# A change to a kernel

A Trainium2 kernel in Tile for eight cores. Each change is traced through the code before it is run; then its result is given, and at the end why.

## The inputs

From the reference program:

~~~python
kernel_name = 'mk_seq_preln_d1_jaxref_r4_509993'
~~~

The reference program's inputs, by name, type and shape, before any split over the cores:

~~~text
L0_attn_x: bfloat16 [4, 1024, 256]
L0_attn_qkv_w: bfloat16 [768, 256]
L0_attn_qkv_b: bfloat16 [768]
L0_attn_proj_w: bfloat16 [256, 256]
L0_attn_proj_b: bfloat16 [256]
L0_ffn_centroids: bfloat16 [8, 256]
L0_ffn_ln_g: bfloat16 [8, 256]
L0_ffn_ln_b: bfloat16 [8, 256]
L0_ffn_w1: bfloat16 [8, 1024, 256]
L0_ffn_b1: bfloat16 [8, 1024]
L0_ffn_w2: bfloat16 [8, 256, 1024]
L0_ffn_b2: bfloat16 [8, 256]
~~~

## The kernel

This version passes the check below. Parts that the changes do not touch are left out, as marked.

~~~python
import contextlib
import numpy as np
import concourse.bass as bass
import concourse.tile as tile
from concourse import mybir
from concourse.kernels.custom_comms.mesh import tile_mesh_allgather_device
from concourse.libnrt import PhysicalAddress, get_dma_mask_from_physical, logical_to_physical_core_id
BF = mybir.dt.bfloat16
F32 = mybir.dt.float32
I16 = mybir.dt.int16
I32 = mybir.dt.int32
ACTF = mybir.ActivationFunctionType
OP = mybir.AluOpType
AX = mybir.AxisListType
P = 128
D = 256
H = 16
S = 1024
Q = 512
E = 8
F = 1024
C = 64
WCOLS = 4360
# ... lines 24 to 29 stand in the diff
def input_shard_spec():
    return {
        "L0_attn_x": (("core_a", "core_b"), None, None),
        "L0_ffn_w1": (SHARD, None, None),
        "L0_ffn_w2": (SHARD, None, None),
        "L0_ffn_b1": (SHARD, None),
        "L0_ffn_b2": (SHARD, None),
        "L0_ffn_ln_g": (SHARD, None),
        "L0_ffn_ln_b": (SHARD, None),
    }
def _tables():
    import ml_dtypes
    bf = ml_dtypes.bfloat16
    half = 8
    freqs = 1.0 / 10000.0 ** (np.arange(half, dtype=np.float64) / half)
    pos = np.arange(S, dtype=np.float64)
    ang = pos[:, None] * freqs[None, :]
    row = np.zeros((32, S))
    row[0:8] = np.cos(ang).T
    row[8:16] = np.cos(ang).T
    row[16:24] = np.sin(ang).T
    row[24:32] = np.sin(ang).T
    csk = np.tile(row, (4, 1))
    r = np.arange(P)[:, None]
    c = np.arange(64)[None, :]
    capq = np.stack([
        np.concatenate([np.where(r <= 2 * c + p, 1.0, 0.0), csk[:, p::2], 2.0 * r + p], axis=1) for p in range(2)
# ... lines 57 to 80 left out
    slots = np.tile((np.arange(E)[:, None] * 256 + np.arange(C)[None, :]).reshape(1, -1), (P, 1)).astype(np.int16)
    return dict(csk=csk.astype(bf), capq=capq.astype(bf), consta=consta, constb=constb, slots=slots)
def kernel(tc: tile.TileContext, ins: dict, outs: list) -> None:
# ... lines 84 to 90 left out
    with contextlib.ExitStack() as es:
        cp = es.enter_context(tc.sbuf_pool(name="const", bufs=1))
        wk = es.enter_context(tc.sbuf_pool(name="work", bufs=2))
        pp = es.enter_context(tc.sbuf_pool(name="pexp", bufs=4))
        psS = es.enter_context(tc.psum_pool(name="psS", bufs=2))
        psO = es.enter_context(tc.psum_pool(name="psO", bufs=1))
        psM = es.enter_context(tc.psum_pool(name="psM", bufs=3))
        def sb(shape, dt, name, pool=cp, **kw):
            kw.setdefault("tag", name)
            return pool.tile(shape, dt, name=name, **kw)
        def M(shape=(P, 512), dt=F32):
            return psM.tile(list(shape), dt, name="M")
# ... lines 103 to 108 left out
        xk = sb([P, 8, D], BF, "xk")
        xv = x[0].rearrange("(t p) d -> p t d", p=P)
        nc.sync.dma_start(out=xk[:, 0:4, :], in_=xv[:, 0:4, :])
        wq = sb([P, 6, D], BF, "wq")
# ... lines 113 to 119 left out
        w1n = sb([P, 8, D], BF, "w1n")
        nc.scalar.dma_start(out=w1n[:], in_=ins["L0_ffn_w1"][0].rearrange("(t p) d -> p t d", p=P))
        gb = sb([2, D], BF, "gb")
# ... lines 123 to 126 left out
        csk = sb([P, S], BF, "csk")
        nc.sync.dma_start(out=csk[:, 0:512], in_=T["csk"][:, 0:512])
        capq = sb([P, 64 + Q + 1], BF, "capq")
        nc.sync.dma_start(out=capq[:], in_=T["capq"][bass.ds(par, 1)].rearrange("o p c -> p (o c)"))
        cap, csq = capq[:, 0:64], capq[:, 64:64 + Q]
        nc.sync.dma_start(out=wq[:, 4:6, :], in_=wqv[:, 4:6, :])
        vb = sb([P, D], BF, "vb")
        nc.sync.dma_start(out=vb[:], in_=ins["L0_attn_qkv_b"][512:768].partition_broadcast(P))
        nc.sync.dma_start(out=xk[:, 4:8, :], in_=xv[:, 4:8, :])
        w2n = sb([P, 2, F], BF, "w2n")
        nc.sync.dma_start(out=w2n[:], in_=ins["L0_ffn_w2"][0].rearrange("(t p) d -> p t d", p=P))
        nc.sync.dma_start(out=csk[:, 512:1024], in_=T["csk"][:, 512:1024])
        b2o = sb([P, D], BF, "b2o")
        nc.sync.dma_start(out=b2o[:], in_=ins["L0_ffn_b2"][0].partition_broadcast(P))
        cb = sb([P, 436], BF, "cb")
        nc.sync.dma_start(out=cb[:], in_=T["constb"][:, :])
        upper, ones, row0 = cb[:, 0:128], cb[:, 128:256], cb[:, 256:384]
        lsel, off, ioe = cb[:, 384:388], cb[:, 388:404], cb[:, 404:420]
        pw = sb([P, 2, D], BF, "pw")
        nc.sync.dma_start(out=pw[:], in_=ins["L0_attn_proj_w"].rearrange("(t p) d -> p t d", p=P))
        cen = sb([E, D], BF, "cen")
        nc.sync.dma_start(out=cen[:], in_=ins["L0_ffn_centroids"][:, :])
        xq = sb([P, 4, D], BF, "xq")
        nc.sync.dma_start(
            out=xq[:].unsqueeze(2),
            in_=x[0].rearrange("(t p two) d -> p t two d", t=4, p=P, two=2)[:, :, bass.ds(par, 1), :],
        )
        pb = sb([P, D], BF, "pb")
        nc.sync.dma_start(out=pb[:], in_=ins["L0_attn_proj_b"][:].partition_broadcast(P))
        pbr = sb([2, P], BF, "pbr")
        nc.sync.dma_start(out=pbr[:], in_=ins["L0_attn_proj_b"].rearrange("(t p) -> t p", p=P))
        slots = sb([P, 512], I16, "slots")
        nc.sync.dma_start(out=slots[:], in_=T["slots"][:, :])
        v32 = sb([P, 8, H, 32], BF, "v32")
        xT = sb([P, 2, S], BF, "xT")
        xh = sb([P, 8, D], BF, "xh")
        mv = sb([P, 8, 2], F32, "mv")
        wT = sb([P, 2, 2, 512], BF, "wT")
        bT = sb([P, 6], BF, "bT")
        bias = sb([P, 2, 4], F32, "bias")
        k32 = sb([P, 4, S], BF, "k32")
# ... lines 168 to 175 stand in the diff
        b1T = sb([P, 8], F32, "b1T")
        b1p = sb([P, 8], BF, "b1p")
        attnT = sb([P, 2, Q], BF, "attnT")
        an = sb([P, 4, 2, P], BF, "an")
        projT = sb([P, 2, 272], BF, "projT")
        ptd = [sb([P, 2, 512], BF, "ptd%d" % i) for i in range(5)]
        ptx = [sb([P, 2, 512], BF, "ptx%d" % i, tag=t) for i, t in enumerate(("hat", "cep", "fin"))]
        pty = sb([P, 2, 2, 512], BF, "pty", tag="xg")
        ptda = [t[:] for t in ptd + ptx] + [pty[:, 0], pty[:, 1]]
        ptd = [t[:] for t in ptd]
        xqT = sb([P, 2, Q], BF, "xqT")
        cT = sb([P, 2, 16], BF, "cT")
        pbT = sb([P, 2], BF, "pbT")
        mv2 = sb([P, 4, 2], F32, "mv2")
        hat = sb([P, 4, D], BF, "hat")
        base = sb([P, 4, D], F32, "base", tag="xk")
        alpha = sb([P, 4], F32, "alpha")
        oh = sb([P, 4, 8], BF, "oh")
        pos = sb([P, 4], F32, "pos")
        sel = sb([P, 4, 512], BF, "sel", tag="w1n")
        selT = sb([P, 2, 4, 256], BF, "selT", tag="xh")
        xg = sb([P, 2, 2, 512], BF, "xg")
        ysb = sb([P, 2, 4, D], BF, "ysb", tag="w1r")
        cep = sb([P, 4, D], BF, "cep")
        fin = sb([P, 2, 512], BF, "fin")
        allf = sb([P, 8, 2, 512], BF, "allf")
        EN = mybir.EngineType
        def keep(n):
            ps = M()
            for _ in range(n):
                nc.tensor.matmul(out=ps[:], lhsT=zero[:, 0:P], rhs=zero[:, 0:1].to_broadcast([P, 512]), start=True, stop=True)
        def A(kind, shape):
            pool = {"S": psS, "O": psO, "M": psM}[kind]
# ... lines 209 to 219 left out
        def ln_xh(hf):
            r = lnr[hf]
            for tt in range(4):
                t = 4 * hf + tt
                nc.vector.tensor_scalar(out=xh[:, t, :], in0=xk[:, t, :], scalar1=mv[:, t, 0:1],
                                        scalar2=r[:, tt:tt + 1], op0=OP.subtract, op1=OP.mult)
        def ln_T(hf, d):
# ... lines 227 to 230 left out
            if d == 1 and hf == 0:
                nc.scalar.copy(out=xT[:, d, hf * 512:(hf + 1) * 512], in_=ps[:])
            else:
                nc.vector.tensor_copy(out=xT[:, d, hf * 512:(hf + 1) * 512], in_=ps[:])
        def qkw(qk):
            ps2 = psS.tile([P, 2, 512], F32, name="S")
            for d in range(2):
                for rt in range(2):
                    nc.tensor.matmul(out=ps2[:, d, rt * 256:(rt + 1) * 256],
                                     lhsT=wq[:, 2 * qk + rt, d * P:(d + 1) * P], rhs=perm, start=True, stop=True)
            nc.scalar.copy(out=wT[:, :, qk, :], in_=ps2[:])
        def qkbias():
# ... lines 243 to 246 left out
            for qk in range(2):
                for g in range(4):
                    nc.tensor.matmul(out=ps[:, qk * 4 + g:qk * 4 + g + 1], lhsT=perm[:, (g % 2) * P:(g % 2 + 1) * P],
                                     rhs=bT[:, 2 * qk + g // 2:2 * qk + g // 2 + 1], start=True, stop=True)
            nc.vector.tensor_copy(out=bias[:].rearrange("p a b -> p (a b)"), in_=ps[:])
        qtmp = {}
        def do_k(hf, g):
# ... lines 254 to 257 left out
            nc.vector.scalar_tensor_tensor(out=k32[:, g, hf * 512:(hf + 1) * 512], in0=ps[:],
                                           scalar=bias[:, 1, g:g + 1], in1=csk[:, hf * 512:(hf + 1) * 512],
                                           op0=OP.add, op1=OP.mult)
        def do_q(hf, g):
            ps = M((P, 2, 256))
            for d in range(2):
                nc.tensor.matmul(out=ps[:, 0, :], lhsT=wT[:, d, 0, g * P:(g + 1) * P],
                                 rhs=xT[:, d, hf * 512:(hf + 1) * 512][:, bass.ds(parq, 256, 2)],
                                 start=(d == 0), stop=(d == 1))
            qt = wk.tile([P, 256], BF, name="qt")
            nc.vector.scalar_tensor_tensor(out=qt[:], in0=ps[:, 0, :], scalar=bias[:, 0, g:g + 1],
                                           in1=csq[:, hf * 256:(hf + 1) * 256], op0=OP.add, op1=OP.mult)
            qtmp[hf, g] = (ps, qt)
        def do_qdup(hf, g):
            ps, qt = qtmp.pop((hf, g))
            nc.tensor.matmul(out=ps[:, 1, :], lhsT=dup, rhs=qt[:], start=True, stop=True)
            if hf == 0 and g >= 2:
                nc.scalar.copy(out=q32[:, g, hf * 256:(hf + 1) * 256], in_=ps[:, 1, :])
# ... lines 276 to 282 left out
        def wv():
            ps = M((P, 2, D), BF)
            for d in range(2):
                for rt in range(2):
                    nc.tensor.transpose(out=ps[:, d, rt * P:(rt + 1) * P], in_=wq[:, 4 + rt, d * P:(d + 1) * P],
                                        identity=ident)
            nc.scalar.copy(out=wvT[:], in_=ps[:])
        def do_v(k2):
            ps = M((P, 2, D))
            for i in range(2):
                kt = 2 * k2 + i
                for d in range(2):
                    nc.tensor.matmul(out=ps[:, i, :], lhsT=xT[:, d, kt * P:(kt + 1) * P], rhs=wvT[:, d, :],
                                     start=(d == 0), stop=(d == 1))
            nc.vector.tensor_tensor(out=v32[:, 2 * k2:2 * k2 + 2, :, 0:16],
                                    in0=ps[:].rearrange("p i (h r) -> p i h r", r=16),
                                    in1=vb[:].rearrange("p (h r) -> p h r", r=16).unsqueeze(1).to_broadcast(
                                        [P, 2, H, 16]), op=OP.add)
        def w_small():
            ps = M((P, 12), BF)
            for d in range(2):
                nc.tensor.transpose(out=ps[:, 2 * d:2 * d + 2], in_=gb[:, d * P:(d + 1) * P], identity=ident[0:2, 0:2])
            nc.tensor.transpose(out=ps[:, 4:12], in_=b1o[:], identity=ident[0:8, 0:8])
            nc.vector.tensor_copy(out=gbT[:].rearrange("p a b -> p (a b)"), in_=ps[:, 0:4])
            nc.vector.tensor_copy(out=lnbT[:], in_=ps[:, 0:4].rearrange("p (a b) -> p a b", b=2)[:, :, 1])
            nc.vector.tensor_copy(out=b1T[:], in_=ps[:, 4:12])
        def do_w(i):
            ps = M((P, 8, P), BF)
            pf = ps[:].rearrange("p a b -> p (a b)")
            if i < 2:
# ... lines 313 to 341 stand in the diff
            res = []
            o = 0
            for kt in (2 * m + 1, 2 * m):
                c0 = max(0, 64 * kt - 256 * hf)
                res.append((kt, c0, 256 - c0, o))
                o += 256 - c0
            return res, o
        stiles = {}
        def do_s(u):
            with tc.high_priority():
                do_s_(u)
        def do_e(u):
            with tc.high_priority():
                do_e_(u)
        def do_s_(u):
            hf, g, m, pr = u
            res, W = widths(hf, m)
            ps = psS.tile([P, 2, 512], F32, name="S")
            if hf == 0 and u != (0, 0, 0, 0):
                nc.tensor.matmul(out=ps[:, 0, :], lhsT=zero[:, 0:P], rhs=zero[:, 0:1].to_broadcast([P, 512]),
                                 start=True, stop=True)
            for kt, c0, w, o in res:
                for jj in range(2):
                    j = 2 * pr + jj
                    if hf == 1:
                        nc.tensor.matmul(out=ps[:, jj, o:o + w], lhsT=k32[:, g, kt * P:(kt + 1) * P],
                                         rhs=q32m[g // 2][:, g % 2, j, c0:256], start=True, stop=True)
                        continue
# ... lines 370 to 374 left out
        def do_e_(u):
            hf, g, m, pr = u
            res, W = widths(hf, m)
            ps = stiles.pop(u)
            if 2 * m >= 4 * hf:
                ring = ptd if hf else ptda
                pt = ring[len(ptiles_used) % len(ring)]
                ptiles_used.append(u)
# ... lines 383 to 387 left out
            if o:
                w1 = res[0][2]
                v = pt[:, :, 64:64 + 2 * w1].rearrange("p j (b c) -> p j b c", b=2)[:, :, :, 0:64]
                eng = nc.vector if pr == 1 or (hf, g, m) == (1, 3, 3) else nc.gpsimd
                eng.tensor_tensor(out=v, in0=v,
                                  in1=cap.unsqueeze(1).unsqueeze(1).to_broadcast([P, 2, 2, 64]), op=OP.mult)
            ptiles[u] = pt
        otiles = {}
        def do_pv(hf, g, m):
            res, W = widths(hf, m)
# ... lines 398 to 401 left out
            pts = [ptiles.pop((hf, g, m, pr)) for pr in range(2)]
            last = (hf, g, m) == (1, 3, 3)
            for _ in range(2 * last):
                nc.tensor.matmul(out=ob[:], lhsT=zero[:, 0:P], rhs=zero[:, 0:1].to_broadcast([P, 512]), start=False,
# ... lines 406 to 416 left out
            for _ in range(3 * last):
                nc.tensor.matmul(out=ob[:, 136:512], lhsT=zero[:, 0:P], rhs=zero[:, 0:1].to_broadcast([P, 376]),
                                 start=False, stop=True, skip_group_check=True)
        def norm_a(hf, g):
            o_ = otiles.pop((hf, g))[:, 0:2 * 4 * 17].rearrange("p (q j r) -> p q j r", q=2, j=4)
            rl = wk.tile([P, 2, 4], F32, name="rl")
            nc.vector.reciprocal(out=rl[:], in_=o_[:, :, :, 16])
            nc.vector.tensor_tensor(
                out=an[:, 2 * hf:2 * hf + 2, g // 2, (g % 2) * 64:(g % 2) * 64 + 64].rearrange(
                    "p q (j r) -> p q j r", r=16),
                in0=o_[:, :, :, 0:16], in1=rl[:].unsqueeze(3).to_broadcast([P, 2, 4, 16]), op=OP.mult)
        def norm_t(hf, c):
# ... lines 429 to 432 left out
        chl = sb([E, 2, D], BF, "chl")
        def prep_0():
            sm = sb([E, 1], F32, "sm")
            nc.scalar.activation(out=chl[:, 1, :], in_=cen[:], func=ACTF.Copy, accum_out=sm[:])
            nc.gpsimd.tensor_scalar(out=sm[:], in0=sm[:], scalar1=1.0 / D, scalar2=None, op0=OP.mult)
            cc_ = sb([E, D], F32, "cc_")
# ... lines 439 to 441 left out
        def prep_T(dt):
# ... lines 443 to 446 left out
        def prep_c():
# ... lines 448 to 455 left out
        def prep_cw():
# ... lines 457 to 464 left out
        def prep_x(d):
# ... lines 466 to 471 left out
        def proj_pre(t, exact=False):
            hf, i = t // 2, t % 2
            if i == 0:
                x2t[hf] = A("S" if exact else "M", (P, 2, 256))
                aft[hf] = A("S" if exact else "M", (P, 5, 8))
                nc.tensor.matmul(out=aft[hf][:, 2:4, :], lhsT=ident, rhs=off.rearrange("p (t e) -> p t e", e=8),
                                 start=True, stop=False, skip_group_check=True)
            ps, af = x2t[hf][:, i, :], aft[hf][:, i, :]
            nc.tensor.matmul(out=ps, lhsT=ident, rhs=xq[:, t, :], start=(i == 0), stop=False, skip_group_check=True)
            nc.tensor.matmul(out=ps, lhsT=row0, rhs=pb[:], start=False, stop=False, skip_group_check=True)
            for d in range(2):
                for k in range(2):
                    nc.tensor.matmul(out=af, lhsT=xqT[:, d, t * P:(t + 1) * P], rhs=cT[:, d, 8 * k:8 * k + 8],
                                     start=False, stop=False, skip_group_check=True)
                for k in range(2):
                    nc.tensor.matmul(out=af, lhsT=pbT[:, d:d + 1].to_broadcast([P, P]),
                                     rhs=cT[:, d, 8 * k:8 * k + 8], start=False, stop=False, skip_group_check=True)
        def proj_g(t, g):
# ... lines 490 to 498 left out
        def gate_a(hf):
# ... lines 500 to 503 left out
            for i, t in enumerate(ts):
                nc.vector.scalar_tensor_tensor(out=sc[:, i, :], in0=aft[hf][:, i, :], scalar=mx[:, i:i + 1],
                                               in1=iv[:, i, :], op0=OP.is_ge, op1=OP.mult)
# ... lines 507 to 509 left out
            nc.vector.tensor_tensor(out=o2, in0=iv, in1=fi[:].unsqueeze(2).to_broadcast([P, 2, 8]), op=OP.is_equal)
            gt[hf] = mx
        def gate_s(hf):
            ts = [2 * hf, 2 * hf + 1]
            sts = []
            for t in ts:
                st = wk.tile([P, 6], F32, name="st")
                nc.vector.bn_stats(out=st[:], in_=x2t[hf][:, t % 2, :])
                sts.append(st)
# ... lines 519 to 522 left out
            nc.vector.tensor_scalar(out=rh[:, 0:2], in0=var, scalar1=1.0 + EPS, scalar2=EPS * EPS, op0=OP.mult,
# ... lines 524 to 527 left out
            nc.gpsimd.tensor_tensor(out=nm[:], in0=mv2[:, 2 * hf:2 * hf + 2, 0], in1=rh[:, 0:2], op=OP.mult)
            nc.gpsimd.tensor_scalar(out=nm[:], in0=nm[:], scalar1=-1.0, scalar2=None, op0=OP.mult)
            rr = rh[:, 2:4]
            mr = wk.tile([P, 2], F32, name="mr")
            nc.gpsimd.tensor_tensor(out=mr[:], in0=mv2[:, 2 * hf:2 * hf + 2, 0], in1=rr, op=OP.mult)
# ... lines 533 to 535 left out
            nc.gpsimd.tensor_tensor(out=th[:], in0=gt.pop(hf)[:], in1=rr, op=OP.mult)
            gt["rh", hf] = rh, nm
            gt["base", hf] = r1, mr, th
        def gate_rank(hf):
# ... lines 540 to 545 left out
        def gate_sel(hf):
            ts = [2 * hf, 2 * hf + 1]
            o2 = oh[:, 2 * hf:2 * hf + 2, :]
            rk = gt.pop(("rk", hf))
            p8 = wk.tile([P, 2, 8], F32, name="p8")
            nc.vector.tensor_tensor(out=p8[:], in0=rk, in1=o2, op=OP.mult)
# ... lines 552 to 555 left out
        def gate_hat(hf):
            rh, nm = gt.pop(("rh", hf))
            t = 2 * hf
            nc.vector.tensor_scalar(out=hat[:, t, :], in0=x2t[hf][:, t % 2, :], scalar1=mv2[:, t, 0:1],
                                    scalar2=rh[:, 0:1], op0=OP.subtract, op1=OP.mult)
            nc.scalar.activation(out=hat[:, t + 1, :], in_=x2t[hf][:, 1, :], func=ACTF.Identity,
                                 bias=nm[:, 1:2], scale=rh[:, 1:2])
        def gate_base(hf):
            r1, mr, th = gt.pop(("base", hf))
            for i, t in enumerate((2 * hf, 2 * hf + 1)):
                nc.vector.tensor_scalar(out=base[:, t, :], in0=x2t[hf][:, i, :], scalar1=r1[:, i:i + 1],
                                        scalar2=mr[:, i:i + 1], op0=OP.mult, op1=OP.subtract)
            nc.scalar.activation(out=th[:], in_=th[:], func=ACTF.Tanh, scale=0.5)
            nc.gpsimd.tensor_scalar(out=alpha[:, 2 * hf:2 * hf + 2], in0=th[:], scalar1=0.5, scalar2=0.5, op0=OP.mult,
                                    op1=OP.add)
        def gate_all(hf):
            gate_a(hf)
            gate_s(hf)
            gate_rank(hf)
            gate_sel(hf)
            gate_hat(hf)
            gate_base(hf)
        def gather_mm(hf, d, kind="M"):
            ps = A(kind, (P, 512))
            for i in range(2):
                t = 2 * hf + i
                nc.tensor.matmul(out=ps[:], lhsT=hat[:, t, d * P:(d + 1) * P], rhs=sel[:, t, :],
                                 start=(i == 0), stop=(i == 1))
            gt["g", hf, d] = ps
        def gather_ev(hf, d):
            ps = gt.pop(("g", hf, d))
            if hf == 1 and d == 1:
                nc.scalar.copy(out=xg[:, hf, d, :], in_=ps[:])
            else:
                nc.vector.tensor_copy(out=xg[:, hf, d, :], in_=ps[:])
        def gather(hf, d):
            gather_mm(hf, d)
            gather_ev(hf, d)
        def mkselT(hf):
            ps = psM.tile([P, 4, 256], BF, name="M")
            for pr in range(4):
                for i in range(2):
                    nc.tensor.transpose(out=ps[:, pr, i * P:(i + 1) * P],
                                        in_=sel[:, 2 * hf + i, pr * P:(pr + 1) * P], identity=ident)
            if hf == 1:
                nc.scalar.copy(out=selT[:, hf], in_=ps[:])
            else:
                nc.vector.tensor_copy(out=selT[:, hf], in_=ps[:])
        hts = {}
        def ffn1_mm(hf, e, kind="M"):
            ps = A(kind, (P, 8, C))
# ... lines 607 to 620 stand in the diff
            ffn1_ev(hf, e)
        def ffn2_mm(hf, pr, kind="M"):
            ps = A(kind, (P, D))
            h2 = [hts.pop((hf, 2 * pr + i)) for i in range(2)]
# ... lines 625 to 631 stand in the diff
            ps = gt.pop(("y", hf, pr))
            nc.vector.tensor_tensor(out=ysb[:, hf, pr, :], in0=ps[:], in1=cep[:, pr, :], op=OP.add)
        def ffn2(hf, pr, kind="M"):
# ... lines 635 to 641 stand in the diff
        def comb_mm(hf, pr):
            if pr == 0:
                cps[hf] = [M((P, D)) for _ in range(2)]
            for i in range(2):
                nc.tensor.matmul(out=cps[hf][i][:], lhsT=selT[:, hf, pr, i * P:(i + 1) * P], rhs=ysb[:, hf, pr, :],
                                 start=(pr == 0), stop=(pr == 3))
        def comb_ev(hf):
            for i in range(2):
                t = 2 * hf + i
                nc.vector.scalar_tensor_tensor(out=fin[:, hf, i * D:(i + 1) * D], in0=cps[hf][i][:],
                                               scalar=alpha[:, t:t + 1], in1=base[:, t, :], op0=OP.mult, op1=OP.add)
        ov = out.rearrange("b (t q two) d -> b q two t d", t=4, q=P, two=2)
        def store(hf, cs):
            for c in cs:
                src = fin[:, hf, :] if c == 0 else allf[:, c, hf, :]
                nc.sync.dma_start(out=ov[c // 2][:, c % 2, 2 * hf:2 * hf + 2, :],
                                  in_=src.rearrange("p (t d) -> p t d", t=2))
        flags = {}
        atf = sb([P, 1], F32, "atf")
        asc = sb([P, 1], F32, "asc")
        gr = sb([P, 2], F32, "gr")
        def gram(qk):
            ps = M((P, 4, 32))
            for g in range(4):
                for j in range(4):
                    for d in range(2):
                        w = wT[:, d, qk, g * P + 32 * j:g * P + 32 * j + 32]
# ... lines 669 to 673 left out
            nc.gpsimd.tensor_tensor(out=b2[:], in0=bias[:, qk, :], in1=bias[:, qk, :], op=OP.mult)
            nc.gpsimd.tensor_tensor(out=rs[:], in0=rs[:], in1=b2[:], op=OP.add)
            nc.vector.tensor_reduce(out=gr[:, qk:qk + 1], in_=rs[:], axis=AX.X, op=OP.max)
        def gram_flag():
# ... lines 678 to 680 left out
            for qk in range(2):
                nc.tensor.matmul(out=ps[:, qk, :], lhsT=g16[:, qk:qk + 1].to_broadcast([P, P]), rhs=ident, start=True,
# ... lines 683 to 685 left out
            nc.vector.tensor_tensor(out=atf[:], in0=m2[:, 0:1], in1=m2[:, 1:2], op=OP.mult)
            nc.vector.tensor_scalar(out=asc[:], in0=atf[:], scalar1=SAFE, scalar2=0.25, op0=OP.is_le, op1=OP.mult)
        def check_mm(hf):
# ... lines 689 to 691 left out
        def check(hf):
# ... lines 693 to 699 left out
        def exact_attn(hf):
# ... lines 701 to 706 left out
            sx = sb([P, S], F32, "sx", tag="xT")
            px = sb([P, S], BF, "px", tag="csk")
            pT = sb([P, 8, P], BF, "pT", tag="wT")
            mk = sb([P, S], F32, "mk", tag="w2n")
# ... lines 711 to 715 left out
            with tc.For_i(0, 2) as t:
                q0 = t * P + hf * 256
                nc.gpsimd.iota(mk[:], pattern=[[1, S]], base=0, channel_multiplier=0,
                               allow_small_or_imprecise_dtypes=True)
                nc.vector.tensor_scalar(out=mk[:], in0=mk[:], scalar1=qlim[:, bass.ds(t, 1)], scalar2=-4e9,
                                        op0=OP.is_gt, op1=OP.mult)
                with tc.For_i(0, 16) as h:
                    nc.vector.tensor_scalar(out=qx[:].unsqueeze(1), in0=q32[:, bass.ds(h // 4, 1), bass.ds(q0, P)],
                                            scalar1=hm[:, bass.ds(h, 1)], scalar2=None, op0=OP.mult)
                    nc.vector.tensor_copy(out=kx.unsqueeze(1), in_=k32[:, bass.ds(h // 4, 1), :])
                    nc.vector.tensor_copy(out=vx[:].unsqueeze(2), in_=v32[:, :, bass.ds(h, 1), :])
                    ps = psS.tile([P, 2, 512], F32, name="S")
# ... lines 728 to 732 left out
                    nc.vector.tensor_scalar(out=sm4[:, 1:2], in0=sm4[:, 0:1], scalar1=-0.25, scalar2=None,
                                            op0=OP.mult)
# ... lines 735 to 737 left out
                    nc.vector.tensor_scalar(out=px[:], in0=px[:], scalar1=sm4[:, 3:4], scalar2=None, op0=OP.mult)
# ... lines 739 to 741 left out
                    nc.scalar.copy(out=pT[:], in_=pt_[:])
                    po = A("S", (P, 32))
                    for kt in range(8):
                        nc.tensor.matmul(out=po[:], lhsT=pT[:, kt, :], rhs=vx[:, kt, :], start=(kt == 0),
                                         stop=(kt == 7))
                    nc.vector.tensor_copy(out=ao[:, bass.ds(h * 16, 16)], in_=po[:, 0:16])
                pa = psO.tile([P, 2, P], BF, name="O")
                for g in range(2):
                    nc.tensor.transpose(out=pa[:, g, :], in_=ao[:, g * P:(g + 1) * P], identity=ident)
                nc.vector.tensor_copy(out=attnT[:, :, bass.ds(q0, P)], in_=pa[:])
            for t in (2 * hf, 2 * hf + 1):
                proj_pre(t, True)
                for g in range(2):
                    proj_g(t, g)
            gate_all(hf)
        def exact_ffn(hf):
            ts = (2 * hf, 2 * hf + 1)
            hT = sb([P, 2, 256], BF, "hT", tag="wq")
            acc = sb([P, 2, D], F32, "acc", tag="csk")
            nc.vector.memset(acc[:], 0.0)
            ps = psO.tile([P, 2, 256], BF, name="O")
            for d in range(2):
                for i, t in enumerate(ts):
                    nc.tensor.transpose(out=ps[:, d, i * P:(i + 1) * P], in_=hat[:, t, d * P:(d + 1) * P],
                                        identity=ident)
            nc.vector.tensor_copy(out=hT[:], in_=ps[:])
            hx = wk.tile([P, 256], BF, name="hx", bufs=1)
            nb = wk.tile([P, 1], F32, name="nb", bufs=1)
# ... lines 770 to 789 stand in the diff
                    nc.vector.scalar_tensor_tensor(out=acc[:, i, :], in0=yx[:, i, :], scalar=ohf[:, i:i + 1],
                                                   in1=acc[:, i, :], op0=OP.mult, op1=OP.add)
            for i, t in enumerate(ts):
                o = base[:, t, :] if hf == 0 else fin[:, hf, i * D:(i + 1) * D]
                nc.vector.scalar_tensor_tensor(out=o, in0=acc[:, i, :], scalar=alpha[:, t:t + 1],
                                               in1=base[:, t, :], op0=OP.mult, op1=OP.add)
            if hf == 0:
                nc.vector.memset(alpha[:, ts[0]:ts[0] + 2], 0.0)
        def guard(hf):
            fl = flags.pop(hf)
            ENG = [EN.PE, EN.Activation, EN.DVE, EN.Pool, EN.SP]
            va = nc.values_load(fl[0:1, 1:2], engines=ENG, skip_runtime_bounds_check_because="only compared")
            with tc.If(va > 0):
                vs = nc.values_load(fl[0:1, 0:1], engines=ENG, skip_runtime_bounds_check_because="only compared")
                with tc.If(vs > 0):
# ... lines 805 to 833 stand in the diff
            nc.gpsimd.memset(v32[:, :, :, 16:17], 1.0)
            keep(8)
            qkw(1)
            ln_stats(0)
            qkw(0)
            qkbias()
            w_small()
            ln_xh(0)
            gram(1)
            gram(0)
            ln_T(0, 0)
            ln_T(0, 1)
            do_q(0, 0)
            gram_flag()
            do_k(0, 0)
            do_qdup(0, 0)
            do_w(0)
            do_s(units[0])
            do_s(units[1])
            wv()
# ... lines 854 to 960 stand in the diff
            guard(0)
            for t in (2, 3):
                proj_g(t, 1)
            ffn1_mm(0, 4, "S")
            gate_a(1)
            gate_rank(1)
            check_mm(1)
            ffn1_mm(0, 5, "S")
            gate_s(1)
            gate_sel(1)
            ffn2_mm(0, 1, "O")
            gate_hat(1)
            gather_mm(1, 0, "M")
            ffn2_ev(0, 1)
            gather_mm(1, 1, "O")
            ffn1_ev(0, 4)
            ffn1_mm(0, 6, "S")
            gather_ev(1, 0)
            gather_ev(1, 1)
            ffn1_mm(1, 0, "M")
            ffn1_ev(0, 5)
            ffn2_mm(0, 2, "O")
            ffn1_mm(0, 7, "S")
            check(1)
            ffn1_ev(1, 0)
            ffn1_ev(0, 6)
            ffn2_ev(0, 2)
            ffn1_mm(1, 1, "S")
            ffn1_ev(0, 7)
            gate_base(1)
            mkselT(1)
            ffn1_ev(1, 1)
            ffn2_mm(0, 3, "O")
            ffn1_mm(1, 2, "S")
            ffn2_ev(0, 3)
            ffn1_ev(1, 2)
            ffn1_mm(1, 3, "S")
            for pr in range(4):
                comb_mm(0, pr)
# ... lines 1000 to 1003 left out
            ks = {4: "S", 5: "S", 6: "M", 7: "S"}
            for pr in range(1, 4):
                if pr < 3:
                    for e in (2 * pr + 2, 2 * pr + 3):
                        ffn1(1, e, ks[e])
                ffn2_mm(1, pr, "O")
                comb_mm(1, pr - 1)
                ffn2_ev(1, pr)
# ... lines 1012 to 1014 left out
        for hf in range(2):
            for arm in tc.SwitchCoreId([EN.Pool, EN.SP], n=128):
                rank = arm.logical % 8
                if rank == 0:
                    store(hf, [0])
                    n = 0
                    for r in range(1, 8):
                        src = logical_to_physical_core_id(arm.logical + r)
                        n += get_dma_mask_from_physical(src, arm.pa.phys).bit_count()
                    cc.wait_inc(cc.sems[hf], n, acquire=[allf[:, :, hf, :]])
                    store(hf, range(1, 8))
                else:
                    dst = logical_to_physical_core_id(arm.logical - rank)
                    pa = PhysicalAddress.from_phys(dst)
                    cc.remote_dma(allf[:, rank, hf, :], fin[:, hf, :], remote_sem=cc.sems[hf], pid=pa.pnc,
                                  routing_id=pa.rid, dma_engine_mask=get_dma_mask_from_physical(arm.pa.phys, dst))
~~~

## The check

Each version is built for the chip and then run in the instruction-level simulator with its race detector on. The run must end, and the outputs must be finite and agree with the reference within bounds. A version can fail by a data race, a semaphore race, a deadlock, NaN or inf, wrong values, a read of memory that it has not written, or a refusal by the build. The simulator fills memory that was never written with NaN and refuses most reads of bytes that still belong to an earlier tile. Tile gives a tile its slot at its first write; tiles of one tag take their slots in the order in which the code first writes them, while other ready work may be reordered; a deadlock over slots is found when the kernel is built.

## Change 1, to the kernel above

~~~diff
--- before.py
+++ after.py
@@ -24,6 +24,8 @@
 GROUPS = [list(range(8))]
 EPS = 1e-5
 PRE = 4
+HOLD = 33
+SLACK = 0.2
 SAFE = 4 * (70 / 72) ** 2
 OVN = C + 0.5
 SHARD = ("core_a", "core_b", "hbm")
@@ -168,8 +170,10 @@
         q32 = sb([P, 4, Q], BF, "q32")
         q32m = [sb([P, 2, 4, 256], BF, "q32m")]
         wvT = sb([P, 2, D], BF, "wvT")
-        mine = sb([P, WCOLS], BF, "mine")
-        every = sb([P, 8, WCOLS], BF, "every")
+        mineA = sb([P, 2048], BF, "mineA")
+        mineB = sb([P, WCOLS - 2048], BF, "mineB")
+        everyA = sb([P, 8, 2048], BF, "everyA")
+        everyB = sb([P, 8, WCOLS - 2048], BF, "everyB")
         w1r = sb([P, 2, F], BF, "w1r")
         gbT = sb([P, 2, 2], F32, "gbT")
         lnbT = sb([P, 2], BF, "lnbT")
@@ -313,29 +317,30 @@
                 for ft in range(8):
                     nc.tensor.transpose(out=ps[:, ft, :], in_=w1n[:, ft, i * P:(i + 1) * P], identity=ident)
                 nc.scalar.copy(out=w1r[:, i, :], in_=pf)
-                nc.vector.tensor_scalar(out=mine[:, i * 1024:(i + 1) * 1024], in0=pf, scalar1=gbT[:, i, 0:1],
+                nc.vector.tensor_scalar(out=mineA[:, i * 1024:(i + 1) * 1024], in0=pf, scalar1=gbT[:, i, 0:1],
                                         scalar2=None, op0=OP.mult)
             else:
                 for k in range(8):
                     ft, dt = (i - 2) * 4 + k // 2, k % 2
                     nc.tensor.transpose(out=ps[:, k, :], in_=w2n[:, dt, ft * P:(ft + 1) * P], identity=ident)
                 if i == 2:
-                    nc.scalar.copy(out=mine[:, i * 1024:(i + 1) * 1024], in_=pf)
+                    nc.scalar.copy(out=mineB[:, (i - 2) * 1024:(i - 1) * 1024], in_=pf)
                 else:
-                    nc.scalar.copy(out=mine[:, i * 1024:(i + 1) * 1024], in_=pf)
-        def w_bias():
+                    nc.scalar.copy(out=mineB[:, (i - 2) * 1024:(i - 1) * 1024], in_=pf)
+        def w_bias_a():
             ps = M((P, 8))
             for i in range(16):
                 ft, d = i // 2, i % 2
                 nc.tensor.matmul(out=ps[:, ft:ft + 1], lhsT=w1r[:, d, ft * P:(ft + 1) * P], rhs=lnbT[:, d:d + 1],
                                  start=(d == 0), stop=(d == 1))
             nc.vector.tensor_tensor(out=b1p[:], in0=ps[:], in1=b1T[:], op=OP.add)
-            nc.vector.tensor_scalar(out=mine[:, 4096:4104], in0=b1p[:], scalar1=-1.0, scalar2=None, op0=OP.mult)
+            nc.vector.tensor_scalar(out=mineB[:, 2048:2056], in0=b1p[:], scalar1=-1.0, scalar2=None, op0=OP.mult)
+        def w_bias_b():
             ps = M((P, D))
             for ft in range(8):
                 nc.tensor.matmul(out=ps[:], lhsT=b1p[:, ft:ft + 1].to_broadcast([P, P]),
-                                 rhs=mine[:, 2048 + ft * 256:2048 + (ft + 1) * 256], start=(ft == 0), stop=(ft == 7))
-            nc.vector.tensor_tensor(out=mine[:, 4104:4360], in0=ps[:], in1=b2o[:], op=OP.add)
+                                 rhs=mineB[:, ft * 256:(ft + 1) * 256], start=(ft == 0), stop=(ft == 7))
+            nc.vector.tensor_tensor(out=mineB[:, 2056:2312], in0=ps[:], in1=b2o[:], op=OP.add)
         ptiles = {}
         ptiles_used = []
         def widths(hf, m):
@@ -607,14 +612,14 @@
             for f in range(8):
                 for d in range(2):
                     nc.tensor.matmul(out=ps[:, f, :],
-                                     lhsT=every[:, e, d * 1024 + f * P:d * 1024 + (f + 1) * P],
+                                     lhsT=everyA[:, e, d * 1024 + f * P:d * 1024 + (f + 1) * P],
                                      rhs=xg[:, hf, d, e * C:(e + 1) * C], start=(d == 0), stop=(d == 1))
             hts[hf, e] = ps
         def ffn1_ev(hf, e):
             ps = hts[hf, e]
             ht = wk.tile([P, 8, C], BF, name="ht", bufs=4)
             nc.vector.tensor_tensor(out=ht[:], in0=ps[:],
-                                    in1=every[:, e, 4096:4104].unsqueeze(2).to_broadcast([P, 8, C]), op=OP.max)
+                                    in1=everyB[:, e, 2048:2056].unsqueeze(2).to_broadcast([P, 8, C]), op=OP.max)
             hts[hf, e] = ht
         def ffn1(hf, e, kind="M"):
             ffn1_mm(hf, e, kind)
@@ -625,7 +630,7 @@
             for f in range(8):
                 for i in range(2):
                     nc.tensor.matmul(out=ps[64 * i:64 * i + 64, :], lhsT=h2[i][:, f, :],
-                                     rhs=every[:, 2 * pr + i, 2048 + f * 256:2048 + (f + 1) * 256],
+                                     rhs=everyB[:, 2 * pr + i, f * 256:(f + 1) * 256],
                                      start=(f == 0), stop=(f == 7), skip_group_check=True)
             gt["y", hf, pr] = ps
         def ffn2_ev(hf, pr):
@@ -635,7 +640,7 @@
             ffn2_mm(hf, pr, kind)
             ffn2_ev(hf, pr)
         def mkcep():
-            ev = every[:, :, 4104:4360].rearrange("p (r two) d -> p two r d", two=2)
+            ev = everyB[:, :, 2056:2312].rearrange("p (r two) d -> p two r d", two=2)
             for i in range(2):
                 nc.vector.tensor_copy(out=cep[64 * i:64 * i + 64], in_=ev[64 * i:64 * i + 64, i])
         cps = {}
@@ -770,20 +775,20 @@
             yx = sb([P, 2, D], F32, "yx", tag="w2n")
             ohf = wk.tile([P, 2], F32, name="ohf", bufs=1)
             with tc.For_i(0, E) as e:
-                nc.vector.tensor_copy(out=yx[:], in_=every[:, bass.ds(e, 1), 4104:4360].to_broadcast([P, 2, D]))
+                nc.vector.tensor_copy(out=yx[:], in_=everyB[:, bass.ds(e, 1), 2056:2312].to_broadcast([P, 2, D]))
                 nc.vector.tensor_copy(out=ohf[:].unsqueeze(2), in_=oh[:, ts[0]:ts[0] + 2, bass.ds(e, 1)])
                 with tc.For_i(0, 8) as f:
-                    def ev(o, w):
-                        return every[:, bass.ds(e, 1), bass.ds(o, w)].rearrange("p a b -> p (a b)")
+                    def ev(o, w, src=everyB):
+                        return src[:, bass.ds(e, 1), bass.ds(o, w)].rearrange("p a b -> p (a b)")
                     ph = A("O", (P, 256))
                     for d in range(2):
-                        nc.tensor.matmul(out=ph[:], lhsT=ev(f * P + d * 1024, P), rhs=hT[:, d, :], start=(d == 0),
+                        nc.tensor.matmul(out=ph[:], lhsT=ev(f * P + d * 1024, P, everyA), rhs=hT[:, d, :], start=(d == 0),
                                          stop=(d == 1))
-                    nc.vector.tensor_copy(out=nb[:], in_=ev(f + 4096, 1))
+                    nc.vector.tensor_copy(out=nb[:], in_=ev(f + 2048, 1))
                     nc.vector.tensor_scalar(out=hx[:], in0=ph[:], scalar1=nb[:], scalar2=None, op0=OP.max)
                     py = A("S", (P, 2, D))
                     for i in range(2):
-                        nc.tensor.matmul(out=py[:, i, :], lhsT=hx[:, i * P:(i + 1) * P], rhs=ev(f * 256 + 2048, 256),
+                        nc.tensor.matmul(out=py[:, i, :], lhsT=hx[:, i * P:(i + 1) * P], rhs=ev(f * 256, 256),
                                          start=True, stop=True)
                     nc.vector.tensor_tensor(out=yx[:], in0=yx[:], in1=py[:], op=OP.add)
                 for i in range(2):
@@ -805,29 +810,45 @@
                     exact_attn(hf)
                 exact_ffn(hf)
         from collections import deque
-        fq = deque()
-        done = set()
-        ready = set()
-        def add(cost, fn, *a, tag=None):
-            fq.append((cost, fn, a, tag))
-        def run1():
-            c, fn, a, tag = fq.popleft()
-            fn(*a)
-            done.add(tag)
-            return c
-        def pump(b):
-            while fq and b > 0:
-                if fq[0][1] is norm_t and fq[0][2] not in ready:
+        fq = []
+        done = {}
+        LAT = dict(gate_a=1.2, gate_rank=.3, gate_hat=3.2, gate_sel=1.8, gate_s=0., check_mm=0., ln_xh=2.5, na=1.2,
+                   gather=1.2, mkcep=.0, hold=0., gath=0.)
+        tp = [23.0]
+        ta = [22.8]
+        def add(cost, fn, *a, tag=None, deps=()):
+            fq.append((cost, fn, a, tag or (fn.__name__,) + a, tuple(deps)))
+        def ready_at(q):
+            return max([0.] + [done.get(d, 1e9) + LAT.get(d[0], 1.2) for d in q[4]])
+        def run1(i=0):
+            q = fq[i]
+            for d in q[4]:
+                assert d in done, (q[3], d)
+            tp[0] = max(tp[0], ready_at(q) if q[0] else 0.) + q[0]
+            fq.pop(i)
+            q[1](*q[2])
+            done[q[3]] = max(tp[0], ready_at(q))
+        def pump(limit):
+            while True:
+                for i, q in enumerate(fq):
+                    if q[0] and ready_at(q) > tp[0] + .1:
+                        continue
+                    if any(d not in done for d in q[4]) or (q[0] and tp[0] + q[0] > limit):
+                        continue
+                    run1(i)
                     break
-                if fq[0][1] is mkcep and n < 32:
-                    break
-                b -= run1()
+                else:
+                    return
         def need(tag):
-            while tag not in done and fq:
-                run1()
+            if tag in done:
+                return
+            i = [q[3] for q in fq].index(tag)
+            for d in fq[i][4]:
+                need(d)
+            run1([q[3] for q in fq].index(tag))
         units = [(0, g, m, pr) for g in range(4) for m in range(2) for pr in range(2)]
         units += [(1, g, m, pr) for g in range(4) for m in range(4) for pr in range(2)]
-        cc = es.enter_context(tc.collective(replica_groups=GROUPS, shared_outs=[every[:], allf[:]], sems=3))
+        cc = es.enter_context(tc.collective(replica_groups=GROUPS, shared_outs=[everyA[:], everyB[:], allf[:]], sems=4))
         with tc.manual_schedule(engines={EN.PE, EN.Activation, EN.DVE, EN.Pool}):
             nc.scalar.activation(out=warm[:], in_=warm[:], func=ACTF.Exp)
             nc.gpsimd.memset(v32[:], 0.0)
@@ -854,107 +875,129 @@
             do_q(0, 1)
             do_k(0, 1)
             do_qdup(0, 1)
-            done.add(("qk", 0, 1))
+            done["qk", 0, 1] = 0
             do_v(0)
             do_v(1)
-            done.add("vA")
+            done["vA"] = 0
             for t_ in ptda:
                 nc.gpsimd.memset(t_[:, :, 0:64], 0.0)
             nc.gpsimd.memset(q32m[0][:], 0.0)
             ln_stats(1)
             prep_0()
-        with contextlib.nullcontext():
-            def gath():
-                inc = cc.remote_dma_broadcast_einops(every[:], mine[:], remote_sem=cc.sems[2],
+        with tc.manual_schedule(engines={EN.PE}):
+            def gathA():
+                inc = cc.remote_dma_broadcast_einops(everyA[:], mineA[:], remote_sem=cc.sems[2],
                                                      repeat="R p f -> S p R f")
-                cc.wait_inc(cc.sems[2], inc, acquire=[every[:]])
+                cc.wait_inc(cc.sems[2], inc, acquire=[everyA[:]])
+            def gathB():
+                inc = cc.remote_dma_broadcast_einops(everyB[:], mineB[:], remote_sem=cc.sems[3],
+                                                     repeat="R p f -> S p R f")
+                cc.wait_inc(cc.sems[3], inc, acquire=[everyB[:]])
             def q_zero():
                 q32m.append(sb([P, 2, 4, 256], BF, "q32n", tag="w2n"))
                 for i in range(8):
                     nc.gpsimd.memset(q32m[1][:, i // 4, i % 4, :], 0.0)
-            def qk(hf, g):
-                add(.22, do_q, hf, g)
-                add(.45, do_k, hf, g)
-                add(.11, do_qdup, hf, g, tag=("qk", hf, g))
-            add(.45, do_w, 1)
+            def qk(hf, g, deps=()):
+                add(.27, do_q, hf, g, deps=deps)
+                add(.53, do_k, hf, g, deps=deps)
+                add(.13, do_qdup, hf, g, tag=("qk", hf, g), deps=[("do_q", hf, g), ("do_k", hf, g)])
+            add(.55, do_w, 1)
             qk(0, 2)
-            add(.45, do_w, 2)
+            add(.55, do_w, 2)
+            add(.0, gathA, deps=[("do_w", 1)])
             qk(0, 3)
             add(0., ln_xh, 1)
-            add(.45, do_w, 3)
-            add(.22, ln_T, 1, 0)
-            add(.22, ln_T, 1, 1)
-            qk(1, 0)
-            add(.5, w_bias)
-            add(.0, gath)
-            add(.0, q_zero)
-            add(.3, do_v, 2)
-            add(.3, do_v, 3, tag="vB")
-            qk(1, 1)
-            add(.2, norm_t, 0, 0)
-            add(.22, prep_T, 0)
-            add(.22, prep_T, 1)
-            add(.1, prep_c)
-            add(.2, prep_x, 0)
-            add(.2, prep_x, 1)
-            add(.2, norm_t, 0, 1)
-            add(.3, prep_cw)
-            qk(1, 2)
-            for t in range(2):
-                add(.3, proj_pre, t)
-                for gg in range(2):
-                    add(.11, proj_g, t, gg)
-            add(.4, gate_a, 0)
-            add(.0, gate_s, 0)
-            add(.1, gate_rank, 0)
-            add(.0, check_mm, 0)
-            add(.0, gate_sel, 0)
-            add(.0, check, 0)
-            add(.0, gate_hat, 0)
-            add(.0, gate_base, 0)
-            qk(1, 3)
+            add(.55, do_w, 3)
+            add(.4, w_bias_a, deps=[("do_w", 1)])
+            add(.27, ln_T, 1, 0, deps=[("ln_xh", 1)])
+            add(.27, ln_T, 1, 1, deps=[("ln_xh", 1)])
+            xt = [("ln_T", 1, 0), ("ln_T", 1, 1)]
+            qk(1, 0, xt)
+            add(1.1, w_bias_b, deps=[("w_bias_a",), ("do_w", 3)])
+            add(.0, gathB, deps=[("w_bias_b",)])
+            add(.0, q_zero, deps=[("do_w", 3)])
+            add(.55, do_v, 2, deps=xt)
+            add(.55, do_v, 3, tag="vB", deps=xt)
+            add(.14, norm_t, 0, 0, deps=[("na", 0, 1)])
+            qk(1, 1, xt)
+            add(.14, prep_T, 0)
+            add(.14, prep_T, 1)
+            add(.2, prep_c)
+            add(.27, prep_x, 0)
+            add(.27, prep_x, 1)
+            add(.14, norm_t, 0, 1, deps=[("na", 0, 3)])
+            add(.25, prep_cw, deps=[("prep_c",)])
+            qk(1, 2, xt + [("q_zero",)])
+            pre = [("prep_x", 0), ("prep_x", 1), ("prep_c",)]
+            pj = [("prep_cw",), ("prep_T", 0), ("prep_T", 1)]
+            add(.4, proj_pre, 0, deps=pre)
+            add(.4, proj_pre, 1, deps=[("proj_pre", 0)])
+            for g in range(2):
+                for t in range(2):
+                    add(.18, proj_g, t, g, deps=[("proj_pre", 1), ("norm_t", 0, g)] + pj)
+            pd = [("proj_g", 0, 1), ("proj_g", 1, 1)]
+            add(.0, gate_a, 0, deps=pd)
+            add(.0, gate_s, 0, deps=pd)
+            add(.1, gate_rank, 0, deps=[("gate_a", 0)])
+            add(.0, gate_sel, 0, deps=[("gate_rank", 0)])
+            add(.02, check_mm, 0, deps=[("gate_rank", 0)])
+            add(.0, check, 0, deps=[("check_mm", 0)])
+            add(.0, gate_hat, 0, deps=[("gate_s", 0), ("gate_rank", 0)])
+            add(.0, gate_base, 0, deps=[("gate_hat", 0)])
+            qk(1, 3, xt + [("q_zero",)])
             for d in range(2):
-                add(.43, gather, 0, d)
-            add(.43, mkselT, 0)
-            add(0., mkcep)
+                add(.53, gather, 0, d, deps=[("gate_hat", 0), ("gate_sel", 0)])
+            add(.55, mkselT, 0, deps=[("gate_sel", 0)])
+            add(0., mkcep, deps=[("gather", 0, 1), ("hold",)])
             for e in range(PRE):
-                add(.53, ffn1, 0, e)
+                add(.5, ffn1, 0, e, deps=[("mkcep",), ("gather", 0, 0), ("gather", 0, 1)])
                 if e % 2 and e > 2:
-                    add(1.1, ffn2, 0, e // 2 - 1)
+                    add(1.07, ffn2, 0, e // 2 - 1, deps=[("ffn1", 0, e - 2)])
             pend = []
-            def flush(k):
-                while len(pend) > k:
+            def flush():
+                while pend:
                     hf, g, m = pend.pop(0)
-                    if hf == 0 and g == 0:
-                        need("vA")
                     if hf == 1 and g == 0 and m == 2:
                         need("vB")
                     do_pv(hf, g, m)
+                    tp[0] += (8 if m % 2 and (hf == 0 or m == 3) else 16 if hf else 12) * .025 + .03
                     if m == (1 if hf == 0 else 3):
                         norm_a(hf, g)
-                        if g % 2:
-                            ready.add((hf, g // 2))
+                        done["na", hf, g] = tp[0]
                         if hf == 1 and g == 1:
-                            fq.insert(min(1, len(fq)), (.2, norm_t, (1, 0), None))
+                            fq.insert(0, (.14, norm_t, (1, 0), ("norm_t", 1, 0), (("na", 1, 1),)))
+            sdone = {0: 22.6, 1: 22.6}
+            eend = {}
+            def e_cost(n):
+                return 2 * widths(units[n][0], units[n][2])[1] / 1200. + .14
             for n, u in enumerate(units):
                 do_e(u)
-                if n == 16:
-                    flush(0)
+                eend[n] = max(ta[0], sdone[n] + .2) + e_cost(n)
+                ta[0] = eend[n]
+                if n == HOLD:
+                    done["hold",] = tp[0]
+                if n + 4 < len(units):
+                    v = units[n + 4]
+                    if v[2] == 0 and v[3] == 0 and v[:2] != (0, 0) and v[:2] != (0, 1):
+                        need(("qk", v[0], v[1]))
                 if n + 2 < len(units):
                     v = units[n + 2]
-                    if v[2] == 0 and v[3] == 0 and v[:2] != (0, 0):
-                        need(("qk", v[0], v[1]))
                     do_s(v)
-                if u[3] == 1:
+                    w = widths(v[0], v[2])[1]
+                    tp[0] = max(tp[0], eend[n] + .1) + (2 * w * .00052 if v[0] else w * .00052 + .35)
+                    sdone[n + 2] = tp[0]
+                if u[3] == 0:
+                    flush()
+                else:
                     pend.append(u[:3])
-                    flush(1)
-                pump(.35)
-            with tc.high_priority():
-                flush(0)
+                if n + 1 < len(units):
+                    pump(max(ta[0], sdone[n + 1] + .2) + e_cost(n + 1) + SLACK)
+            for t in (2, 3):
+                proj_pre(t)
+            flush()
             while fq:
                 run1()
             for t in (2, 3):
-                proj_pre(t)
                 proj_g(t, 0)
         with tc.manual_schedule(engines={EN.PE, EN.Activation, EN.DVE, EN.Pool}):
             norm_t(1, 1)
~~~

### Trace

1. The hunks in order.
 - `HOLD`, `SLACK`: new constants.
 - `mine`/`every` become `mineA`/`everyA` (2048 columns) and `mineB`/`everyB` (2312).
 - `do_w` and `w_bias_a`/`w_bias_b`: new column offsets, bias split in two.
 - `ffn1_mm`, `ffn1_ev`, `ffn2_mm`, `mkcep`, `exact_ffn`: the same reads under new names.
 - The queue: FIFO becomes a list with deps, a time model (`tp`, `ta`, `LAT`), an out-of-order `pump` and a recursive `need`. `sems=4`.
 - Queue phase: `manual_schedule(engines={EN.PE})`, two gathers (sems 2 and 3), new deps, a changed `flush`, and `proj_pre(2)`, `proj_pre(3)` before the last flush.

2. Columns. `do_w(0)`, `do_w(1)` write `mineA` 0:1024 and 1024:2048. `do_w(2)`, `do_w(3)` write `mineB` 0:2048, `w_bias_a` 2048:2056, `w_bias_b` 2056:2312, and 4360-2048 = 2312. Readers use `d * 1024 + f * P` in `everyA`, and `f * 256`, 2048:2056 and 2056:2312 in `everyB`. In `exact_ffn`, `ev(f + 2048, 1)` reads column 2048+f, as required. Each name has its writer, and the totals per partition are unchanged.

3. Semaphores. Stores use `cc.sems[hf]`, which is 0 and 1; gathers use 2 and 3, one each. No two streams share a count.

4. What replaces FIFO order? `pump` skips any item of nonzero cost whose `tp[0] + q[0] > limit`, and `need` runs only the listed deps. So an ordering that FIFO gave and `deps` omits is lost. Candidates: `add(.0, q_zero, deps=[("do_w", 3)])` omits `do_w` 2, and `add(.55, do_v, 3, tag="vB", deps=xt)` omits `do_v` 2. Between `do_q` and `do_qdup`, and between `proj_pre` and the gates, psM slots (`bufs=3`) stay held. The time model is plain Python, so it can be run by hand.

5. Costs. hf 0: W = 448 (m0), 192 (m1), e = .887, .46, s = .583, .45, pv = .33, .23. hf 1: W = 512, 512, 448, 192, e = .993, .993, .887, .46, s = .532, .532, .466, .2, pv = .43, .43, .43, .23.
 First trip, n=0: eend = 22.8+.887 = 23.687; `do_s` of unit 2 gives tp = 23.787+.45 = 24.237; limit = 23.687+.887+.2 = 24.773. Headroom is .536, so `do_w` 1 (.55) is skipped. `do_q(0,2)`, `ln_xh(1)` (cost 0) and `prep_T(0)` (.14) run, tp = 24.647.

6. Next trips. n=3: headroom .374, `do_q(0,3)` runs. n=4: `need(("qk",0,2))` runs `do_k` (27.43) and `do_qdup` (ready 28.63), tp 28.76. n=5: `prep_T(1)`. n=7: .374, `ln_T(1,0)`. n=8: `need(("qk",0,3))`, tp 33.66. n=11: `ln_T(1,1)`. n=12: `need(("qk",1,0))`, tp 39.96. n=13: `norm_t(0,0)`. n=15: headroom .4+.993-.33-.532 = .531, again below .55; `do_q(1,1)` and `prep_c` run. n=16, 17: `prep_x`. n=18: `norm_t(0,1)`. n=19: `prep_cw`. n=20: `need(("qk",1,1))`, tp 48.65. No `do_w` and no `do_v` has come from the queue yet.

7. n=22: `flush` pops (1,0,2), and `need("vB")` runs `do_v(3)` alone. `do_v(2)`, which writes v32 for kt 4 and 5, has not been issued, yet `do_pv(1,0,2)` uses kt 5 and 4. v32 holds the memset zeros there, with ones in column 16. That would give finite wrong attention if the kernel ran.

8. Onward, with T = sdone of unit 25 = 51.66. n=24: tp T+.762, limit T+1.393, headroom .63: `do_w(1)` runs, then `gathA`. n=25: tp T+1.845, limit T+2.387, headroom .542, so `do_w` 2 (.55) misses. `w_bias_a` is not ready until T+2.51. `proj_pre(0)` (.4) fits and is issued. n=26: headroom .20, nothing. n=27: headroom .52, `do_w` 2 misses again; `w_bias_a` runs.

9. n=28: unit 32 is (1,2,0,0), so `need(("qk",1,2))` goes to `do_q(1,2)`, whose deps lead to `q_zero`, then `do_w` 3. `do_w(3)` and `q_zero` run; `do_w(2)` is still queued. Does that close a cycle? `q_zero` puts `q32n` on `tag="w2n"` in a `bufs=1` pool. Its memset takes the slot only once every accessor of `w2n` is done, and `do_w(2)` is one: `in_=w2n[:, dt, ft * P:(ft + 1) * P]`. `do_s` of unit 32 has `rhs=q32m[g // 2]` with g=2, so it reads `q32n` on PE at n=30. PE order is the code's order. The PE budget does not free `do_w(2)` before then unless a pump at n=28 or 29 has room.

10. Does it? At n=28 `need` adds `do_w(3)` .55, then waits 1.2 for `do_w` 3's latency before `do_q`, plus `do_k` and the 1.2 for `do_qdup`: tp grows by over 3.5 µs, while the limit comes from units 28 and 29, near T+5. No room at n=28. For n=29 the headroom may be small too, but this is not needed for the finding in the next step.

11. The psM slots at n=28. `proj_pre(0)` took two: `x2t[hf] = A(...)` and `aft[hf] = A(...)`, both "M" with `exact=False`. Their readers, `gate_a`, `gate_hat` and `gate_base` among them, depend on `proj_g(0,1)` and `proj_g(1,1)`, and `proj_pre(1)` is not issued either. `do_w(3)` borrows the third slot and returns it. `do_q(1,2)` takes it and keeps it until `do_qdup` reads `ps[:, 1, :]`. Then `do_k(1,2)` needs an M tile (its allocating line is left out; it uses `in0=ps[:]` after PE matmuls, and `need` calls it before `do_qdup`). All three slots are held by tiles whose releases need PE instructions that come later in the PE order: `do_qdup(1,2)`, `proj_pre(1)`, `proj_g`. In the old FIFO, qk(1,2) finished before `proj_pre(0)` and the gates preceded qk(1,3).

12. Remaining places. In the tail, `proj_pre(2)` holds two M slots while the rest of the queue uses the third, one tile at a time; `ht` has four slots for PRE = 4. These close.

13. Ranking. The PE order written at n=25 to 28 holds all psM slots and then asks for another, and `q32n` waits for `w2n` whose last reader comes later on PE. Both are slot cycles seen when the kernel is built, ahead of the wrong v32 values of step 7. The hand-run margins at n=25 (.542 against .55) are narrow but follow from exact constants. The forecast is a deadlock at the build.

Verdict before the run: it deadlocks (chance of passing: 7 in 100).

### Result

The version deadlocked.

~~~text
concourse.bass_interp.DeadlockException: Deadlock detected!
Tile q32n_1058 (needed by I-1059, InstMemset from kernel.py::899) is waiting for a slot of tag 'w2n' of pool 'const' (bufs=1); all of that tag's slots are held by w2n_145.
Tile M_1072 (needed by I-1073, InstMatmult from kernel.py::260) is waiting for a slot of tag 'M' (without tag= or offset=, a tile's tag is its name) of pool 'psM' (bufs=3); all of that tag's slots are held by M_1067, M_983, M_984.
If the tiles on a line above must be live at the same time, raise bufs= for their tag or give some of them another tag.
Core 0, ins I-1074, InstMatmult from kernel.py::260 deadlocked waiting for instruction I-1073, InstMatmult from kernel.py::260 to start in instruction I-1074
Core 0, ins I-1075, InstTensorScalarPtr from kernel.py::262 deadlocked waiting for instruction I-1074, InstMatmult from kernel.py::260 to complete in instruction I-1075
Core 0, ins I-1076, InstMatmult from kernel.py::277 deadlocked waiting for instruction I-1074, InstMatmult from kernel.py::260 to start in instruction I-1076
Core 0, ins I-1077, InstTensorCopy from kernel.py::281 deadlocked waiting for instruction I-1076, InstMatmult from kernel.py::277 to complete in instruction I-1077
Core 0, ins I-1078, InstTensorCopy from kernel.py::286 deadlocked waiting for instruction I-1059, InstMemset from kernel.py::899 to complete in instruction I-1078
Core 0, ins I-1078, InstTensorCopy from kernel.py::286 deadlocked waiting for instruction I-1077, InstTensorCopy from kernel.py::281 to complete in instruction I-1078
Core 0, ins I-1079, InstTensorCopy from kernel.py::286 deadlocked waiting for instruction I-1060, InstMemset from kernel.py::899 to complete in instruction I-1079
Core 0, ins I-1079, InstTensorCopy from kernel.py::286 deadlocked waiting for instruction I-1077, InstTensorCopy from kernel.py::281 to complete in instruction I-1079
Core 0, ins I-1080, InstTensorCopy from kernel.py::286 deadlocked waiting for 
~~~

## Trying a fix

Steps 9 and 11: `q32n_1058` waits on `w2n_145`; `M_1072` on `M_983`, `M_984` (likely `proj_pre(0)`) and `M_1067` (likely `do_q(1,2)`). The message is cut. `deps` must restore FIFO's orders: `do_w`, `do_v`, qk groups around the gates, `gate_a` before `gate_s`, all `proj_g`, gathers before `mkcep`.

~~~diff
--- before.py
+++ after.py
@@ -899,14 +899,14 @@
                     nc.gpsimd.memset(q32m[1][:, i // 4, i % 4, :], 0.0)
             def qk(hf, g, deps=()):
-                add(.27, do_q, hf, g, deps=deps)
+                add(.27, do_q, hf, g, deps=list(deps) + [("qk",) + divmod(4 * hf + g - 1, 4)])
                 add(.53, do_k, hf, g, deps=deps)
                 add(.13, do_qdup, hf, g, tag=("qk", hf, g), deps=[("do_q", hf, g), ("do_k", hf, g)])
             add(.55, do_w, 1)
             qk(0, 2)
-            add(.55, do_w, 2)
+            add(.55, do_w, 2, deps=[("do_w", 1)])
             add(.0, gathA, deps=[("do_w", 1)])
             qk(0, 3)
             add(0., ln_xh, 1)
-            add(.55, do_w, 3)
+            add(.55, do_w, 3, deps=[("do_w", 2)])
             add(.4, w_bias_a, deps=[("do_w", 1)])
             add(.27, ln_T, 1, 0, deps=[("ln_xh", 1)])
@@ -918,5 +918,5 @@
             add(.0, q_zero, deps=[("do_w", 3)])
             add(.55, do_v, 2, deps=xt)
-            add(.55, do_v, 3, tag="vB", deps=xt)
+            add(.55, do_v, 3, tag="vB", deps=xt + [("do_v", 2)])
             add(.14, norm_t, 0, 0, deps=[("na", 0, 1)])
             qk(1, 1, xt)
@@ -931,12 +931,12 @@
             pre = [("prep_x", 0), ("prep_x", 1), ("prep_c",)]
             pj = [("prep_cw",), ("prep_T", 0), ("prep_T", 1)]
-            add(.4, proj_pre, 0, deps=pre)
+            add(.4, proj_pre, 0, deps=pre + pj + [("qk", 1, 2)])
             add(.4, proj_pre, 1, deps=[("proj_pre", 0)])
             for g in range(2):
                 for t in range(2):
                     add(.18, proj_g, t, g, deps=[("proj_pre", 1), ("norm_t", 0, g)] + pj)
-            pd = [("proj_g", 0, 1), ("proj_g", 1, 1)]
+            pd = [("proj_g", t, g) for g in range(2) for t in range(2)]
             add(.0, gate_a, 0, deps=pd)
-            add(.0, gate_s, 0, deps=pd)
+            add(.0, gate_s, 0, deps=pd + [("gate_a", 0)])
             add(.1, gate_rank, 0, deps=[("gate_a", 0)])
             add(.0, gate_sel, 0, deps=[("gate_rank", 0)])
@@ -945,9 +945,9 @@
             add(.0, gate_hat, 0, deps=[("gate_s", 0), ("gate_rank", 0)])
             add(.0, gate_base, 0, deps=[("gate_hat", 0)])
-            qk(1, 3, xt + [("q_zero",)])
+            qk(1, 3, xt + [("q_zero",), ("gate_sel", 0), ("gate_base", 0)])
             for d in range(2):
                 add(.53, gather, 0, d, deps=[("gate_hat", 0), ("gate_sel", 0)])
             add(.55, mkselT, 0, deps=[("gate_sel", 0)])
-            add(0., mkcep, deps=[("gather", 0, 1), ("hold",)])
+            add(0., mkcep, deps=[("gather", 0, 1), ("hold",), ("gathA",), ("gathB",)])
             for e in range(PRE):
                 add(.5, ffn1, 0, e, deps=[("mkcep",), ("gather", 0, 0), ("gather", 0, 1)])
~~~

The `do_w` chain puts every reader of `w2n` and `w1n` before `q32n` and `sel`. At most one `do_q` tile is open, and never beside both tiles of `proj_pre(0)`, so three M slots suffice. `need(("qk", 1, 3))` at n=36 now pulls the whole gate chain; its `na` tags exist by then. The left-out allocations of `gate_rank`, `check_mm` and `norm_t`, and a fault in the tail, remain the risk. Chance of passing: 77 in 100.

The patched version passed the check.

The run confirms that the patched version builds and passes; it was not run on a chip. The patch cures both slot waits, but adds more order than they need: `do_q(0,3)` can no longer go ahead of qk(0,2), an overlap of step 6. No run tested a hunk alone, so the chain on `do_q`, the `gathA` and `gathB` deps and the `proj_g` list are not proven necessary. `prep_c` still lists no `prep_T` dep.

## Why change 1 failed

A tile gets a slot only when every accessor of the tile that held it is done, and a release that needs a later PE instruction never comes while PE waits for the slot. The first half is the stated slot rule; the second follows from the fixed PE order of `manual_schedule(engines={EN.PE})`. Before the change the FIFO put `do_w(2)` ahead of `q_zero`, and qk(1,2) and qk(1,3) on either side of `proj_pre(0)` and its gates.

On a chip. The build stops while the instructions are being ordered, so no program exists and nothing reaches a chip.

The trace in hindsight. The forecast was right, and steps 9 and 11 decided it. Step 10 counts one wait of 1.2 before `do_q(1,2)`; the model adds a second, for `q_zero`, which is not in `LAT`, and the finding of no room at n=28 stands. Step 10 leaves n=29 open: there tp is .63 past sdone of unit 30 and the limit .86 past it, so the headroom is .23 and `do_w` 2 misses again; the message's `q32n` line settles that `do_w(2)` had not released `w2n` at the stop. Step 11 rests on left-out `do_k` lines for the allocation, which the message bears out. Step 12 was not reached by that run: it does not show that the gates of `proj_pre(0)` are issued before `proj_pre(2)`, and it passes over the psM slots at n=36. In the patched version the deps of qk(1,3) settle both. Step 7's early `do_v(3)` was never run; the patched version lists `do_v` 2 for `vB`.

To carry over. When a FIFO of work becomes a queue that skips items, list for every shared tag and every small PSUM pool which items read or hold a slot, and check that the deps order all of them, directly or through other deps, and not only the last.
